# A change to a kernel

A Trainium2 kernel in raw Bass. Each change is traced through the code before it is run; then its result is given, and at the end why.

## The inputs

From the reference program:

~~~python
kernel_name = 'mk_conv_preact_d2_conv_nhwc256_9af07e'
~~~

The reference program's inputs, by name, type and shape:

~~~text
x: float32 [16, 112, 112, 256]
L0_conv_kernel: float32 [3, 3, 256, 1]
L1_conv_ca_w1: float32 [16, 256]
L1_conv_ca_w2: float32 [256, 16]
L1_conv_lsa_w: float32 [7, 7, 2, 1]
L1_conv_A: float32 [1, 16]
L1_conv_d_w: float32 [1, 1]
L1_conv_d_b: float32 [1]
L1_conv_B_w: float32 [16, 1]
L1_conv_B_b: float32 [16]
L1_conv_C_w: float32 [16, 1]
L1_conv_C_b: float32 [16]
L1_conv_bn_gamma: float32 [256]
L1_conv_bn_beta: float32 [256]
~~~

## The kernel

This version passes the check below. Parts that the changes do not touch are left out, as marked.

~~~python
import concourse.bass as bass
from concourse import mybir
from contextlib import ExitStack
def binary_conv_then_gated_ssm_block(
    nc: bass.Bass,
    x_d: bass.AP,
    conv_k_d: bass.AP,
    w1_d: bass.AP,
    w2_d: bass.AP,
    lsa_d: bass.AP,
    A_d: bass.AP,
    d_w_d: bass.AP,
# ... lines 13 to 20 left out
):
# ... lines 22 to 26 left out
    AX = mybir.AxisListType.X
    P = 128
    NB, H, W, C = x_d.shape
    HW = H * W
    NJ = C // P
    GS = C // 32
    RS = 16
    NS = H // RS
    SP = RS * W
    NT = SP // P
    TG = NT // 2
    TP = TG * P
    RT = TP // W
    HB = RT // 2 * W
    NTILE = NS * NJ * 2
    H2 = H // 2
    HP, WP = H2 + 2, W + 2
    PACK = 64.0
    HALF = (PACK + 1) / 2
    ROUND = 1.5 * 2 ** 23 * PACK
# ... lines 47 to 51 left out
    NPQ = HW // P
    TC = 1024
    NQB = -(-NT // 4)
    EPS = 1e-5
    assert HB * 2 == TP and NT % 2 == 0 and NB % GI == 0
    x1_d = nc.dram_tensor("x1_scratch", (NB, NJ, P, HW), fp32, kind="Internal").ap()
    feat_d = nc.dram_tensor("feat_scratch", (2, NB, HW), fp32, kind="Internal").ap()
    ssm_d = nc.dram_tensor("ssm_scratch", (NGRP, 3, GI, HW), fp32, kind="Internal").ap()
    y_d = nc.dram_tensor("y_scratch", (NGRP, 2 * GI, HW), fp32, kind="Internal").ap()
    bands_d = nc.dram_tensor("bands_scratch", (H, KS * 2 * H), fp32, kind="Internal").ap()
    gate_d = nc.dram_tensor("gate_scratch", (3, NB, HW), bf16, kind="Internal").ap()
    ctx = ExitStack()
    with ctx:
        def sb(name, shape, dt=fp32):
            return ctx.enter_context(nc.sbuf_tensor(name, shape, dt))
        def pb(name, shape, dt=fp32):
            return ctx.enter_context(nc.psum_tensor(name, shape, dt))
# ... lines 69 to 74 stand in the diff
        xc = [sb(f"xc{b}", [P, NJ, SP]) for b in range(2)]
        xg = [xc[b // 2][:, :, :].rearrange("p j n -> p (j n)")[:, b % 2 * SP:(b % 2 + 1) * SP].rearrange(
# ... lines 77 to 79 left out
        signs_raw = sb("signs", [P, NJ * HP * WP], bf16)
        signs = signs_raw[:, :].rearrange("p (j h w) -> p j h w", j=NJ, h=HP)
        border = sb("border", [P, NJ])
        hsum = sb("hsum", [P, SP])
        squares = hsum[:, 0:SP // 2].bitcast(bf16)
        SQ = TP // 4
        srow = [hsum[:, SP // 2 + b * 2 * SQ:SP // 2 + (b + 1) * 2 * SQ].rearrange("p (a n) -> p a n", a=2)
                for b in range(2)]
        scratch = sb("scratch", [P, 4 * TP], fp16)
        packed, low_p = ([scratch[:, (2 * k + b) * TP:(2 * k + b + 1) * TP] for b in range(2)] for k in range(2))
# ... lines 90 to 94 left out
        groups = sb("groups", [P, P])
# ... lines 96 to 98 left out
        w1 = sb("w1", [P, NJ, NRED])
        w2 = sb("w2", [NRED, C])
        xsum_p = sb("xsum_p", [P, NJ, 2 * NS])
        x1max_p = sb("x1max_p", [P, NJ, 2 * NS])
        x1sq_p = sb("x1sq_p", [P, NJ, NS])
        xsum = sb("xsum", [P, NJ])
        mean0 = sb("mean0", [P, NJ])
        nmean0 = sb("nmean0", [P, NJ])
        st = sb("st", [P, 16, NJ])
        fc_in = sb("fc_in", [P, NJ, 2])
        hid2 = sb("hid2", [NRED, 2])
        hid = sb("hid", [NRED, 1])
        cur = sb("cur", [P, 2, NJ])
# ... lines 112 to 114 left out
        pmax = sb("pmax", [P, 2 * NS * TG])
        pmax_rows = sb("pmax_rows", [2 * NS * TG, P])
# ... lines 117 to 120 left out
        turn = bank[0:2]
        tile_ps = bank[2]
        max_ps = [bank[3][:, 0:512], bank[3][:, 512:1024]]
        grp_ps = tile_ps[:, 1008:1008 + NJ]
        st_ps = tile_ps[:, 1000:1000 + 2 * NJ]
        hid_ps = tile_ps[0:NRED, 960:962]
        gate_ps = tile_ps[:, 980:980 + NJ]
        x_strips = x_d.rearrange("b h w c -> b (h w) c")
# ... lines 129 to 131 left out
        NU = H2 // RT
        assert NU == NS and NTILE == 4 * NU and NU >= 4
# ... lines 134 to 143 stand in the diff
        class Steps:
            def __init__(self, eng, done, base):
# ... lines 146 to 167 left out
        x_in = [sem(f"x_in{b}") for b in range(3)]
        turned = sem("turned")
        evacuated = sem("evacuated")
        xsum_made = sem("xsum_made")
        grp_made = sem("grp_made")
        mean_steps = sem("mean_steps")
        sign_steps = sem("sign_steps")
        signs_made = sem("signs_made")
# ... lines 176 to 179 left out
        squared = sem("squared")
        stored = [[sem(f"stored{u}_{j}") for j in range(NJ)] for u in range(NU)]
# ... lines 182 to 191 left out
        gexp_in = sem("gexp_in")
# ... lines 193 to 205 left out
        SIGN_STEPS = 2 * NJ + NJ * NU
        ST1, ST2, ST3, ST5, ST6 = 7, 6, 8, 1, 6
        ST_STEPS = ST1 + ST2 + ST3 + ST5 + ST6
        NP = 2 * NU
        NRED_STEPS = 2 * NP
# ... lines 211 to 233 stand in the diff
                def load_next_g(i, c):
                    sp.wait_ge(maxed, i * NP + c - 3)
                    sp.wait_ge(summed, i * NP + c - 3)
                    load_g(i, c)
# ... lines 238 to 244 stand in the diff
                                 srow[s % 2][0:P:32, :, :]).then_inc(sum_out[s % 2], 16)
                def max_out(i):
# ... lines 247 to 249 left out
                for dst, src in ((kraw, conv_k_d), (w1, w1_d), (w2, w2_d), (gammas, gamma_d), (betas, beta_d)):
                    sp.dma_start(dst[:], src).then_inc(params_in, 16)
                for p in range(3):
                    load_x(0, p)
                sp.dma_start(lsa[:, :], lsa_d.broadcast_to([H, KS * KS * 2])).then_inc(lsa_in, 16)
                for p in range(3, NP):
                    load_next_x(0, p)
# ... lines 257 to 265 left out
                def image(i):
                    more, channels = i + 1 < NB, i >= 1
                    if more:
                        sp.wait_ge(turned, i * NTILE + NTILE)
                        for p in range(3):
                            load_x(i + 1, p)
# ... lines 272 to 274 left out
                    if channels:
                        for u in range(NU):
                            for j in range(NJ):
                                sp.wait_ge(stored[u][j], i * 16)
                        if i == 1:
                            sp.wait_ge(bands_out, 16)
                        if i >= 2:
                            sp.wait_ge(maxed, (i - 1) * NP)
                            sp.wait_ge(summed, (i - 1) * NP)
                        for c in range(4):
                            load_g(i - 1, c)
# ... lines 286 to 301 stand in the diff
                        sums_out(i - 1, 4)
                for i in range(NB):
# ... lines 304 to 310 left out
                for u in range(NU):
                    for j in range(NJ):
                        sp.wait_ge(stored[u][j], 16 * NB)
                sp.wait_ge(feats_out, 16 * NB + 1)
                for b in range(2):
                    sp.wait_ge(sum_out[b], NB * 16 * turns(b, 2, NS) + 1)
            @block.gpsimd
            def _(pool):
# ... lines 319 to 322 left out
                steps(nc.gpsimd.memset(groups[:, :], 1.0))
                view = groups[:, :].rearrange("p (g c) -> p g c", c=GS)
                steps(nc.gpsimd.affine_select(out=view, in_=view, compare_op=ALU.is_ge, fill=0.0,
                                              base=0, pattern=[[-GS, P // GS], [0, GS]], channel_multiplier=1))
                steps(nc.gpsimd.affine_select(out=view, in_=view, compare_op=ALU.is_ge, fill=0.0,
                                              base=GS - 1, pattern=[[GS, P // GS], [0, GS]], channel_multiplier=-1))
# ... lines 329 to 335 left out
            @block.scalar
            def _(act):
# ... lines 338 to 350 stand in the diff
                def pack(i, k, first):
                    u, j = divmod(k, NJ)
                    act.wait_ge(convolved, i * (NU * NJ) + k + 1)
                    if not (first and k < 2):
                        act.wait_ge(added, i * NTILE + 2 * k - 2)
                    nc.scalar.activation(packed[k % 2].rearrange("p (b n) -> p b n", b=2),
                                         banks(turn[k % 2], HB), ACT.Identity, bias=border[:, j:j + 1],
                                         accum_out=packsum_p[:, j, u:u + 1]).then_inc(unpack_in, 1)
                def square(i, u, j, first):
# ... lines 360 to 366 stand in the diff
                    act.wait_ge(var_made, i + 1)
                    nc.scalar.activation(st[:, 6, :], st[:, 5, :], ACT.Ln).then_inc(ln_made, 1)
# ... lines 369 to 373 left out
                def gate_exp(i):
                    act.wait_ge(gexp_in, i + 1)
                    nc.scalar.activation(st[:, 12, :], st[:, 11, :], ACT.Exp).then_inc(gexp_made, 1)
                def apply_gate(i, c, resident=False):
# ... lines 378 to 380 left out
                    if resident and c >= 4:
                        act.wait_ge(maxed, i * NP + c - 3)
                        act.wait_ge(summed, i * NP + c - 3)
                    if not resident:
                        act.wait_ge(g_in[b], i * (16 * turns(b, 4, NP)) + 16 * (c // 4 + 1))
                    for j in range(NJ):
                        src = xt[:, j, c * TP:(c + 1) * TP] if resident else xg[b][:, j, :]
                        ins = nc.scalar.activation(xg[b][:, j, :], src, ACT.Identity, bias=gbias[:, j:j + 1],
# ... lines 389 to 394 left out
                def average(i, c):
                    s, b = c // 2, c // 2 % 2
                    act.wait_ge(summed, i * NP + c + 1)
                    if c % 2 == 0:
# ... lines 399 to 416 stand in the diff
                        if h == 1 and i >= 2:
# ... lines 418 to 420 left out
                        if h == 0 and channels:
# ... lines 422 to 424 left out
                        if h == 1 and channels:
                            gate_exp(i - 1)
                        if h >= 3 and channels:
# ... lines 428 to 434 stand in the diff
                        average(i - 1, 9)
                    evacuate_next(2)
                    evacuate_next(3)
# ... lines 438 to 448 stand in the diff
                        apply_gate(i - 1, 13)
# ... lines 450 to 458 left out
                for c in range(NP):
# ... lines 460 to 462 left out
                average(NB - 1, NP - 1)
                max_rows(NB - 1)
            @block.vector
            def _(dve):
# ... lines 467 to 469 left out
                steps(nc.vector.tensor_scalar(kval[:, :, :], kraw[:, :, :], 0.0, 4.0, ALU.is_ge, ALU.mult))
                steps(nc.vector.tensor_scalar(kval[:, :, :], kval[:, :, :], -2.0, None, ALU.add))
                steps(nc.vector.tensor_reduce(border[:, :], kval[:, :, :], AX, ALU.add))
# ... lines 473 to 478 left out
                for dh in range(KS):
                    for m in range(2 * KS):
# ... lines 481 to 485 left out
                        else:
                            dve.wait_ge(band_steps, n - 2 * KS + 1)
                            ins = nc.vector.scalar_tensor_tensor(
                                bands0[:, dw, k, :], shifts[:, dh:dh + H], lsa[:, at:at + 1], bands0[:, dw, k, :],
                                ALU.mult, ALU.add)
                        ins.then_inc(band_steps, 1)
                def sums_of_x(i):
                    dve.wait_ge(evacuated, i * NTILE + NTILE)
                    nc.vector.tensor_reduce(xsum[:, :], xsum_p[:, :, :], AX, ALU.add).then_inc(xsum_made, 1)
                def mean_of_x(i):
                    steps = Steps(dve, mean_steps, i * 2)
# ... lines 497 to 522 stand in the diff
                    b = k % 2
                    base = i * (3 * NU * NJ) + 3 * k
                    dve.wait_ge(unpack_in, i * (NU * NJ) + k + 1)
                    nc.vector.tensor_scalar(low_p[b], packed[b], ROUND, ROUND, ALU.add, ALU.subtract
                                            ).then_inc(unpack_steps, 1)
                    dve.wait_ge(unpack_steps, base + 1)
                    nc.vector.tensor_tensor(packed[b], packed[b], low_p[b], ALU.subtract).then_inc(unpack_steps, 1)
                    nc.vector.tensor_scalar(low_p[b], low_p[b], 1.0 / PACK, 0.0, ALU.mult, ALU.add,
# ... lines 531 to 537 stand in the diff
                m1, e2, d, var, rs, t, xmean = (st[:, k, :] for k in (2, 3, 4, 5, 7, 8, 10))
                def image_sums(i):
                    steps = Steps(dve, st_steps, i * ST_STEPS)
                    dve.wait_ge(added, i * NTILE + NTILE)
                    steps(nc.vector.tensor_reduce(st[:, 9, :], x1max_p[:, :, :], AX, ALU.max))
                    steps(nc.vector.tensor_reduce(t, packsum_p[:, :, :], AX, ALU.add))
                    steps(nc.vector.tensor_tensor(t, t, xsum[:, :], ALU.add))
                    dve.wait_ge(unpack_steps, i * (3 * NU * NJ) + 3 * NU * NJ)
                    steps(nc.vector.tensor_reduce(st[:, 15, :], lowsum_p[:, :, :], AX, ALU.add))
                    steps(nc.vector.scalar_tensor_tensor(st[:, 0, :], st[:, 15, :], 1.0 - PACK, t, ALU.mult, ALU.add))
                    steps(nc.vector.tensor_copy(xmean, mean0[:, :]))
                    if i >= 1:
                        reduce_blocks(i - 1, 10)
                    dve.wait_ge(squared, i * (NS * NJ) + NS * NJ)
                    steps(nc.vector.tensor_reduce(st[:, 1, :], x1sq_p[:, :, :], AX, ALU.add))
                    dve.sem_inc(sums_made, 1)
                    assert steps.n == ST1
                def image_variance(i):
                    steps = Steps(dve, st_steps, i * ST_STEPS + ST1)
                    dve.wait_ge(st_made, i + 1)
                    steps(nc.vector.tensor_scalar(m1, st_ps[:, 0:NJ], 1.0 / (GS * HW), None, ALU.mult))
                    steps(nc.vector.tensor_scalar(e2, st_ps[:, NJ:2 * NJ], 1.0 / (GS * HW), None, ALU.mult))
                    steps(nc.vector.tensor_tensor(d, m1, xmean, ALU.subtract))
                    steps(nc.vector.tensor_tensor(d, d, d, ALU.mult))
                    steps(nc.vector.tensor_tensor(var, e2, d, ALU.subtract))
                    steps(nc.vector.tensor_scalar(var, var, 0.0, EPS, ALU.max, ALU.add))
                    dve.sem_inc(var_made, 1)
                    assert steps.n == ST2
                def attention_inputs(i):
# ... lines 567 to 570 left out
                    steps(nc.vector.tensor_scalar(t, t, -0.5, 1.5, ALU.mult, ALU.add))
                    steps(nc.vector.tensor_tensor(rs, rs, t, ALU.mult))
                    steps(nc.vector.scalar_tensor_tensor(t, st[:, 0, :], 1.0 / HW, m1, ALU.mult, ALU.subtract))
# ... lines 574 to 578 left out
                def gate_argument(i):
# ... lines 580 to 582 left out
                    dve.sem_inc(gexp_in, 1)
                    assert steps.n == ST5
                def image_gate(i):
                    steps = Steps(dve, st_steps, i * ST_STEPS + ST1 + ST2 + ST3 + ST5)
                    dve.wait_ge(gexp_made, i + 1)
                    steps(nc.vector.tensor_scalar(st[:, 13, :], st[:, 12, :], 1.0, None, ALU.add))
# ... lines 589 to 596 left out
                def max_halves(i, c):
                    dve.wait_ge(gated, i * NP + c + 1)
# ... lines 599 to 602 left out
                def reduce_blocks(i, c):
# ... lines 604 to 606 left out
                    for q in range(2):
                        t0, t1 = 4 * q, min(4 * q + 4, TG)
                        dve.wait_ge(max_turned, i * NRED_STEPS + 2 * c + q + 1)
                        nc.vector.tensor_reduce(pmax[:, c * TG + t0:c * TG + t1],
                                                max_ps[q][:, 0:(t1 - t0) * P].rearrange("p (t c) -> p t c", c=P),
                                                AX, ALU.max).then_inc(reduced, 1)
                sums_of_x(0)
                mean_of_x(0)
                for h in range(4):
                    make_signs(0, h // 2, h % 2)
                def image(i):
                    more, channels = i + 1 < NB, i >= 1
                    for h in range(NP):
                        u, j = divmod(h, NJ)
                        if u + 2 < NU:
                            make_signs(i, u + 2, j)
                        if h >= 4 and channels:
                            max_halves(i - 1, h - 4)
                        if h >= 5 and channels:
# ... lines 626 to 629 left out
                        if h == 0 and channels:
                            gate_argument(i - 1)
                        if h == 1 and channels:
                            image_gate(i - 1)
# ... lines 634 to 644 stand in the diff
                        max_halves(i - 1, 11)
                        max_halves(i - 1, 12)
                    attention_inputs(i)
                    if channels:
# ... lines 649 to 658 left out
                for c in range(NP):
                    if c + 1 < NP:
                        max_halves(NB - 1, c + 1)
                    reduce_blocks(NB - 1, c)
            @block.tensor
            def _(pe):
# ... lines 665 to 675 stand in the diff
                    for t in range(TG):
                        ins = nc.tensor.transpose(turned_ps(n)[:, t * P:(t + 1) * P],
                                                  xin[b][:, t, j * P:(j + 1) * P], ident[:, :])
                    ins.then_inc(turned, 1)
# ... lines 680 to 689 stand in the diff
                    pe.wait_ge(fc_in_made, i + 1)
                    for j in range(NJ):
# ... lines 692 to 699 left out
                def channel_sums(i, c):
                    pe.wait_ge(gated, i * NP + c + 1)
# ... lines 702 to 707 left out
                def blocks_back(i, c):
                    pe.wait_ge(maxed, i * NP + c + 1)
                    if c == 0 and i >= 1:
                        pe.wait_ge(rows_made, i)
                    for q in range(2):
                        if c >= 1:
                            pe.wait_ge(reduced, i * NRED_STEPS + 2 * c + q - 1)
                        for t in range(4 * q, min(4 * q + 4, TG)):
# ... lines 716 to 719 left out
                for n in range(NTILE):
                    turn_tile(0, n, n == 0)
# ... lines 722 to 726 left out
                def channels_late(i, c):
                    pe.wait_ge(averaged, i * NP + c)
                    channel_sums(i, c)
                    blocks_back(i, c)
                def image(i):
# ... lines 732 to 749 stand in the diff
                                r = u * RT + b * (RT // 2) + dh
                                moving = signs[:, j, r:r + RT // 2, dw:dw + W]
                                ins = nc.tensor.matmul(turn[h % 2][:, b * 512:b * 512 + HB], taps[:, j, t, :],
                                                       moving, start=t == 0, stop=t == 8)
                        ins.then_inc(convolved, 1)
                        if h == 0:
# ... lines 756 to 758 left out
                            if channels:
                                hidden(i - 1)
                        if h == 1:
                            if channels:
                                gate(i - 1)
                            if i >= 2:
                                channels_late(i - 2, NP - 1)
                        if h == 3 and i >= 2:
                            max_rows(i - 2)
                        if h >= 5 and channels:
# ... lines 769 to 779 stand in the diff
                        turn_next(1)
                    if channels:
                        channels_late(i - 1, 9)
                    turn_next(2)
# ... lines 784 to 794 stand in the diff
                    channels_late(NB - 2, c)
                max_rows(NB - 2)
                hidden(NB - 1)
                gate(NB - 1)
                for c in range(NP):
                    pe.wait_ge(averaged, (NB - 1) * NP + (c if c >= 9 else c - 1))
# ... lines 801 to 804 left out
        NQ = HW // KP
# ... lines 806 to 814 left out
        NROW = 3
        rows = [stage[:, (4 + k) * TC:(5 + k) * TC] for k in range(NROW)]
# ... lines 817 to 819 left out
        WQ = W + KS - 1
        GW = GI * W
        signs32 = signs_raw[0:H, :].bitcast(fp32)
        fpad = [signs32[:, k * NB * WQ:(k + 1) * NB * WQ].rearrange("p (b w) -> p b w", w=WQ) for k in range(2)]
        s_out = signs32[:, 2 * NB * WQ:2 * NB * WQ + NB * W]
# ... lines 825 to 829 left out
        chunks = [(k, g, c0, min(TC, HW - c0)) for k, g in enumerate(order) for c0 in range(0, HW, TC)]
# ... lines 831 to 863 left out
        IB = max(1, 512 // W)
# ... lines 865 to 867 left out
        with nc.Block() as block:
            @block.sync
            def _(sp):
# ... lines 871 to 874 left out
                def load_rows(n):
# ... lines 876 to 879 left out
                    sp.dma_start(rows[b][0:KR, 0:w],
# ... lines 881 to 893 left out
                def load_y(k):
                    done = (k + 1) * NCG
                    for b in range(2):
                        sp.wait_ge(y_out[b], 16 * turns(b, 2, done))
                    if k >= 1:
                        sp.wait_ge(split_made, k)
                    for q in range(2):
                        sp.dma_start(y_in[q].rearrange("h (b w) -> h b w", w=W),
                                     y_d[order[k], q * GI:(q + 1) * GI, :].rearrange("b (h w) -> h b w", w=W)
                                     ).then_inc(y_back, 16)
                def store_gates(k):
                    g = order[k]
                    sp.wait_ge(split_made, k + 1)
                    for q in range(3):
                        sp.dma_start(gate_d[q, g * GI:(g + 1) * GI, :].rearrange("b (h w) -> h b w", w=W),
                                     split[:, q, :].rearrange("h (b w) -> h b w", w=W)).then_inc(gates_out, 16)
# ... lines 910 to 912 left out
                for k in range(2):
                    sp.dma_start(fpad[k][:, :, PAD:PAD + W],
                                 feat_d[k, :, :].rearrange("b (h w) -> h b w", w=W)).then_inc(conv_in, 16)
# ... lines 916 to 940 left out
            def _(act):
# ... lines 942 to 948 left out
                for b in range(NSB):
                    k = min(IB, NB - b * IB)
                    ins = nc.scalar.activation(s_out[:, b * IB * W:(b * IB + k) * W],
                                               s_bank[b // 2][0:H, (b % 2) * 512:(b % 2) * 512 + k * W],
# ... lines 953 to 977 left out
            def _(dve):
# ... lines 979 to 981 left out
                nc.vector.tensor_reduce(states[:, :], ident[:, :].rearrange("p (s i) -> p i s", i=GI), AX, ALU.add
# ... lines 983 to 993 left out
                steps(nc.vector.tensor_scalar(z_px, m_px, dcol[:, 0:1], dcol[:, 1:2], ALU.mult, ALU.add))
                steps(nc.vector.scalar_tensor_tensor(e_px, z_px, -1.0, z_px, ALU.mult, ALU.min))
                dve.wait_ge(delta_act, 1)
                steps(nc.vector.tensor_scalar(u_px, e_px, 1.0, None, ALU.add))
                steps(nc.vector.scalar_tensor_tensor(e_px, u_px, -1.0, e_px, ALU.add, ALU.subtract))
                dve.wait_ge(delta_act, 2)
                steps(nc.vector.tensor_tensor(l_px, l_px, e_px, ALU.subtract))
                steps(nc.vector.scalar_tensor_tensor(l_px, z_px, 0.0, l_px, ALU.max, ALU.add))
                steps(nc.vector.tensor_tensor(u_px, l_px, m_px, ALU.mult))
                steps(nc.vector.tensor_tensor(e_px, u_px, m_px, ALU.mult))
                def scan(n):
# ... lines 1005 to 1011 left out
                    nc.vector.tensor_tensor_scan(hs[n % 2][:, 0:w], decay[n % ND][:, 0:w], dx_ps[n % 2][0:R, 0:w],
                                                 0.0 if c0 == 0 else hs[(n - 1) % 2][:, TC - 1:TC],
                                                 ALU.mult, ALU.add).then_inc(scanned, 1)
                YS = 7
                def join_y(k):
# ... lines 1017 to 1019 left out
                    y0 = y_in[0].rearrange("h (b w) -> h b w", w=W)
# ... lines 1021 to 1125 left out
        with nc.Block() as block:
            @block.sync
            def _(sp):
# ... lines 1129 to 1131 left out
                def step(it, more):
                    for n in range(NN):
                        if n < NS or more:
# ... lines 1135 to 1148 left out
            def _(act):
                act.sem_inc(squared3, Q3)
                with act.Fori(0, NIT) as it:
                    for n in range(NN):
                        for j in range(NJ):
                            act.wait_ge(u_made3, it * (2 * NN) + 2 * n + j + 1 + U3)
                            u = xc[n % 2][:, j, :]
                            nc.scalar.activation(u, u, ACT.Square,
# ... lines 1157 to 1162 left out
            def _(dve):
                dve.sem_inc(u_made3, U3)
                with dve.Fori(0, NIT) as it:
                    for n in range(NN):
# ... lines 1167 to 1172 left out
                        for j in range(NJ):
                            dve.wait_ge(squared3, it * (2 * NN) + 2 * (n - 2) + j + 1 + Q3)
                            nc.vector.scalar_tensor_tensor(
                                fours(xc[n % 2][:, j, :]), fours(slots[s][:, j, :]), curs[:, h, j:j + 1],
                                gate_ps3[n % 2], ALU.add, ALU.mult,
                                accum_out=g1_p[:, j, s:s + 1]).then_inc(u_made3, 1)
                        if s == NS - 1:
                            dve.wait_ge(squared3, it * (2 * NN) + 2 * (n + 1) + Q3)
                            dve.wait_ge(u_made3, it * (2 * NN) + 2 * (n + 1) + U3)
                            for k, t in ((0, g1_p), (1, g2_p)):
                                nc.vector.tensor_reduce(bnsum[:, bass.ds(it * 2 + h, 1), k * NJ:(k + 1) * NJ],
                                                        t[:, :, :].rearrange("p (o j) s -> p o j s", o=1),
                                                        AX, ALU.add).then_inc(reduced3, 1)
                steps = Steps(dve, bn_steps, 0)
                dve.wait_ge(reduced3, 2 * NB)
                count = 1.0 / (NB * HW)
# ... lines 1189 to 1192 left out
                steps(nc.vector.tensor_reduce(bn[:, 0:2, :].rearrange("p a j -> p (a j)"),
                                              wsum[:, :, :].rearrange("p b k -> p k b"), AX, ALU.add))
                mean, e2, t, var, rs = (bn[:, k, :] for k in (0, 1, 2, 3, 5))
                steps(nc.vector.tensor_scalar(bn[:, 0:2, :], bn[:, 0:2, :], count, None, ALU.mult))
                steps(nc.vector.tensor_tensor(t, mean, mean, ALU.mult))
                steps(nc.vector.tensor_tensor(var, e2, t, ALU.subtract))
                steps(nc.vector.tensor_scalar(var, var, 0.0, EPS, ALU.max, ALU.add))
# ... lines 1200 to 1203 left out
                steps(nc.vector.tensor_scalar(t, t, -0.5, 1.5, ALU.mult, ALU.add))
# ... lines 1205 to 1207 left out
                steps(nc.vector.tensor_tensor(t, mean, scale, ALU.mult))
# ... lines 1209 to 1229 left out
        with nc.Block() as block:
            @block.sync
            def _(sp):
                for s in range(NS):
                    sp.sem_inc(arrived4[s], 32)
                def step(it, more):
                    for n in range(NN):
                        h, s = divmod(n, NS)
                        sp.wait_ge(staged, it * (NN * TG) + (n + 1) * TG + E4)
                        sp.dma_start(out_strips[image_at(it, h), s * SP:(s + 1) * SP, :].rearrange("(p t) c -> p t c", t=NT),
                                     outs[n % 2][:, :, :]).then_inc(written[n % 2], 16)
                        if n < NS or more:
# ... lines 1242 to 1250 left out
            def _(pe):
# ... lines 1252 to 1258 left out
                def step(it, more):
                    for n in range(NN):
                        if n + 2 < NN or more:
                            spread(it, n + 2)
                        pe.wait_ge(x2_made, it * (2 * NN) + 2 * (n + 1) + X4)
                        for k in range(TG):
                            if k != 3:
                                pe.wait_ge(staged, it * (NN * TG) + n * TG + (k if k > 3 else k + 1))
# ... lines 1267 to 1278 left out
            def _(act):
# ... lines 1280 to 1282 left out
                def relu(it, n):
                    h = n // NS % 2
                    for j in range(NJ):
                        act.wait_ge(u_made4, it * (2 * NN) + 2 * n + j + 1)
                        u = xc[n % 2][:, j, :]
                        nc.scalar.activation(u, u, ACT.Relu, bias=bn[:, 7, j:j + 1],
                                             scale=curs[:, h, NJ + j:NJ + j + 1]).then_inc(relu_made, 1)
                relu(0, 0)
                def step(it, more):
                    for n in range(NN):
                        if n + 1 < NN or more:
                            relu(it, n + 1)
                        act.wait_ge(written[n % 2], it * (16 * NS) + 16 * (n // 2) + W4)
                        for k in range(TG):
                            act.wait_ge(turned4, it * (NN * TG) + n * TG + k + 1)
# ... lines 1298 to 1305 left out
            def _(dve):
                def make_u(it, n, first=False):
# ... lines 1308 to 1315 left out
                    for j in range(NJ):
                        nc.vector.scalar_tensor_tensor(
                            fours(xc[n % 2][:, j, :]), fours(slots[s][:, j, :]), curs[:, h, j:j + 1],
                            gate_ps4, ALU.add, ALU.mult).then_inc(u_made4, 1)
                dve.sem_inc(x2_made, X4)
                make_u(0, 0, True)
                def step(it, more):
                    for n in range(NN):
                        if n + 1 < NN or more:
                            make_u(it, n + 1)
                        for j in range(NJ):
# ... lines 1327 to 1329 left out
                            nc.vector.tensor_tensor(x1, u, x1, ALU.add).then_inc(x2_made, 1)
# ... lines 1331 to 1335 left out
def kernel(**inputs):
    import numpy as np
    import concourse.bacc as bacc
    from concourse.bass_utils import run_bass_kernel_spmd
    a = {name: np.asarray(value) for name, value in inputs.items()}
    C = a["x"].shape[3]
    halves = lambda v: v.reshape(C // 128, 128, -1).transpose(1, 0, 2)
    arrays = {
# ... lines 1344 to 1353 left out
        "C_w": a["L1_conv_C_w"],
        "C_b": a["L1_conv_C_b"],
# ... lines 1356 to 1362 stand in the diff
        args.append(nc.dram_tensor(name, v.shape, mybir.dt.from_np(v.dtype), kind="ExternalInput").ap())
    out = nc.dram_tensor("out_dram", a["x"].shape, mybir.dt.float32, kind="ExternalOutput").ap()
    binary_conv_then_gated_ssm_block(nc, *args, out)
    return run_bass_kernel_spmd(nc, [arrays], core_ids=[0]).results[0]["out_dram"]
~~~

## The check

Each version is built for the chip and then run in the instruction-level simulator with its race detector on. The run must end, and the outputs must be finite and agree with the reference within bounds. A version can fail by a data race, a semaphore race, a deadlock, NaN or inf, wrong values, a read of memory that it has not written, or a refusal by the build. The simulator fills memory that was never written with NaN and refuses most reads of bytes that still belong to an earlier tile. The race detector takes semaphore waits and drains, with what follows from them, as order. Queue order serves between TensorE's matmuls and transposes, except in the row-tile case below; on another engine it does not order a compute instruction's write after an earlier compute instruction's read, whatever the distance. It also counts as data races, when nothing orders them, two engines on one PSUM bank and 32-partition quadrant, reads included; two matmuls from different row tiles of one tiling mode into one bank and quadrant; and two Pool instructions in which different Q7 cores both read or both write the same 16 partitions, the cores being counted from each operand's start partition. A wait on an engine's compute instruction covers its earlier compute instructions. Most reads of SBUF or PSUM bytes last written under another tensor's name are refused, padding included.

## Change 1, to the kernel above

~~~diff
--- before.py
+++ after.py
@@ -69,6 +69,7 @@
         def sem(name):
             return ctx.enter_context(nc.semaphore(name))
         xt = sb("xt", [P, NJ, HW])
+        last_unit = sb("last_unit", [P, NJ, 2, TP])
         stage = sb("stage", [P, 4 * SP])
         xin = [stage[:, b * SP:(b + 1) * SP].rearrange("p (t c) -> p t c", c=C) for b in range(3)]
         xm = [stage[:, 3 * SP + b * TP:3 * SP + (b + 1) * TP] for b in range(2)]
@@ -134,10 +135,16 @@
         def unit_px(u, part):
             p0 = part * H2 * W + u * TP
             return p0, p0 + TP
-        def unit_part(j, u, part):
+        def beside(i, u):
+            return u == NU - 1 and (NB - 1 - i) % 2 == 1
+        def unit_part(i, j, u, part):
+            if beside(i, u):
+                return last_unit[:, j, part, :]
             p0, p1 = unit_px(u, part)
             return xt[:, j, p0:p1]
-        def unit(j, u):
+        def unit(i, j, u):
+            if beside(i, u):
+                return last_unit[:, j, :, :]
             return xt[:, j, :].rearrange("p (a n) -> p a n", a=2)[:, :, u * TP:(u + 1) * TP]
         def banks(t, n):
             return t.rearrange("p (b n) -> p b n", n=512)[:, :, 0:n]
@@ -211,23 +218,26 @@
         def sum_ps(c):
             return (tile_ps if c >= 11 else turn[0 if c >= 9 else c % 2])[:, 0:SQ]
         def tile(n):
-            u, part, j = n // 4, n // 2 % 2, n % 2
-            return (u, j, part) if u == NU - 1 else (u, part, j)
+            u, part, j = (n // 4 - 1) % NU, n // 2 % 2, n % 2
+            return (u, j, part) if n >= NTILE - 4 else (u, part, j)
+        def pair(k):
+            return (k - 2) % NP
         rows_ps = max_ps[1][0:2 * NS * TG, 384:384 + P]
         def turned_ps(n):
-            return turn[1] if n >= 4 * (NU - 2) and n % 2 else tile_ps
+            return turn[1] if n >= NTILE - 4 and n % 2 else tile_ps
         def turns(b, ring, n):
             return (n + ring - 1 - b) // ring
         with nc.Block() as block:
             @block.sync
             def _(sp):
-                def load_x(i, p):
+                def load_x(i, k):
+                    p = pair(k)
                     p0, p1 = unit_px(p // 2, p % 2)
-                    sp.dma_start(xin[p % 3], x_strips[i, p0:p1, :].rearrange("(p t) c -> p t c", t=TG)
-                                 ).then_inc(x_in[p % 3], 16)
-                def load_next_x(i, p):
-                    sp.wait_ge(turned, i * NTILE + 2 * (p - 3) + 2)
-                    load_x(i, p)
+                    sp.dma_start(xin[k % 3], x_strips[i, p0:p1, :].rearrange("(p t) c -> p t c", t=TG)
+                                 ).then_inc(x_in[k % 3], 16)
+                def load_next_x(i, k):
+                    sp.wait_ge(turned, i * NTILE + 2 * (k - 3) + 2)
+                    load_x(i, k)
                 def load_g(i, c):
                     sp.dma_start(xg[c % 4], x1_d[i, :, :, c * TP:(c + 1) * TP].rearrange("j c n -> c j n")
                                  ).then_inc(g_in[c % 4], 16)
@@ -238,7 +248,7 @@
                 def store(i, u, j):
                     sp.wait_ge(added, i * NTILE + 4 * u + 2 * j + 2)
                     sp.dma_start(x1_d[i, j, :, :].rearrange("c (a n) -> c a n", a=2)[:, :, u * TP:(u + 1) * TP],
-                                 unit(j, u)).then_inc(stored[u][j], 16)
+                                 unit(i, j, u)).then_inc(stored[u][j], 16)
                 def sums_out(i, s):
                     sp.wait_ge(averaged, i * NP + 2 * s + 2)
                     sp.dma_start(feat_d[0, i, s * SP:(s + 1) * SP].rearrange("(a q n) -> q a n", a=2, q=4),
@@ -286,16 +296,14 @@
                     for h in range(NP):
                         if h >= 1:
                             store(i, (h - 1) // 2, (h - 1) % 2)
-                        if h >= 4 and more:
-                            load_next_x(i + 1, h - 1)
+                        if h >= 3 and more:
+                            load_next_x(i + 1, h)
                         if h >= 5 and channels:
                             load_next_g(i - 1, h - 1)
                         if h == 4 and i >= 2:
                             max_out(i - 2)
                         if h >= 6 and h % 2 == 0 and channels:
                             sums_out(i - 1, (h - 6) // 2)
-                    if more:
-                        load_next_x(i + 1, NP - 1)
                     store(i, NU - 1, NJ - 1)
                     if channels:
                         load_next_g(i - 1, NP - 1)
@@ -338,13 +346,14 @@
                 nc.scalar.preload_act_table_set("natural_log_exp_and_others")
                 for b in range(2):
                     act.sem_inc(sum_out[b], 1)
-                def evacuate(i, n, reuse):
+                def evacuate(i, n):
                     u, part, j = tile(n)
-                    if reuse:
-                        act.wait_ge(stored[u][j], i * 16)
-                        act.wait_ge(squared, (i - 1) * NP + NJ * u + j + 1)
+                    ago = 2 if u == NU - 1 else 1
+                    if i >= ago:
+                        act.wait_ge(stored[u][j], (i - ago + 1) * 16)
+                        act.wait_ge(squared, (i - ago) * NP + NJ * u + j + 1)
                     act.wait_ge(turned, i * NTILE + n + 1)
-                    dst = unit_part(j, u, part).rearrange("c (p t) -> c p t", t=TG)
+                    dst = unit_part(i, j, u, part).rearrange("c (p t) -> c p t", t=TG)
                     src = turned_ps(n)[:, 0:TP].rearrange("c (t p) -> c p t", t=TG)
                     nc.scalar.activation(dst, src, ACT.Identity,
                                          accum_out=xsum_p[:, j, 2 * u + part:2 * u + part + 1]).then_inc(evacuated, 1)
@@ -360,7 +369,7 @@
                     act.wait_ge(added, i * NTILE + 4 * u + 2 * j + 2)
                     if not (first and u == 0 and j == 0):
                         act.wait_ge(squared, i * (NU * NJ) + u * NJ + j)
-                    nc.scalar.activation(squares.rearrange("p (a n) -> p a n", a=2), unit(j, u),
+                    nc.scalar.activation(squares.rearrange("p (a n) -> p a n", a=2), unit(i, j, u),
                                          ACT.Square, bias=nmean0[:, j:j + 1],
                                          accum_out=x1sq_p[:, j, u:u + 1]).then_inc(squared, 1)
                 def inverse_deviation(i):
@@ -399,18 +408,18 @@
                         act.wait_ge(sum_out[b], i * (16 * turns(b, 2, NS)) + 16 * (s // 2) + 1)
                     nc.scalar.activation(srow[b][:, c % 2, :], sum_ps(c), ACT.Identity).then_inc(averaged, 1)
                 for n in range(NTILE):
-                    evacuate(0, n, False)
+                    evacuate(0, n)
                 def image(i):
                     first, more, channels = i == 0, i + 1 < NB, i >= 1
                     for h in range(NP):
                         u, j = divmod(h, NJ)
-                        if h >= 4 and more:
-                            evacuate(i + 1, 2 * (h - 4), True)
+                        if h >= 2 and more:
+                            evacuate(i + 1, 2 * (h - 2))
                         pack(i, h, first)
                         if h >= 5 and channels:
                             average(i - 1, h - 5)
-                        if h >= 4 and more:
-                            evacuate(i + 1, 2 * (h - 4) + 1, True)
+                        if h >= 2 and more:
+                            evacuate(i + 1, 2 * (h - 2) + 1)
                         if h == 0 and i >= 2:
                             average(i - 2, 11)
                             average(i - 2, 12)
@@ -428,7 +437,7 @@
                             apply_gate(i - 1, h - 3)
                     def evacuate_next(n):
                         if more:
-                            evacuate(i + 1, 4 * (NU - 2) + n, True)
+                            evacuate(i + 1, NTILE - 4 + n)
                     evacuate_next(0)
                     evacuate_next(1)
                     if channels:
@@ -438,11 +447,7 @@
                     if channels:
                         average(i - 1, 10)
                     square(i, NU - 1, 0, first)
-                    evacuate_next(4)
-                    evacuate_next(5)
                     square(i, NU - 1, 1, first)
-                    evacuate_next(6)
-                    evacuate_next(7)
                     if channels:
                         apply_gate(i - 1, 11)
                         apply_gate(i - 1, 12)
@@ -497,26 +502,26 @@
                     dve.wait_ge(grp_made, i + 1)
                     steps(nc.vector.tensor_scalar(mean0[:, :], grp_ps, 1.0 / (GS * HW), None, ALU.mult))
                     steps(nc.vector.tensor_scalar(nmean0[:, :], mean0[:, :], -1.0, None, ALU.mult))
-                def compare(dst, rows_of, j, op1, v):
-                    r0, r1 = rows_of
-                    return nc.vector.tensor_scalar(dst, xt[:, j, r0 * W:r1 * W].rearrange("p (h w) -> p h w", w=W),
-                                                   mean0[:, j:j + 1], v, ALU.is_ge, op1)
+                def x_rows(i, j, u, part, r0, r1):
+                    return unit_part(i, j, u, part).rearrange("p (h w) -> p h w", w=W)[:, r0:r1, :]
+                def compare(dst, x, j, op1, v):
+                    return nc.vector.tensor_scalar(dst, x, mean0[:, j:j + 1], v, ALU.is_ge, op1)
                 def make_signs(i, u, j):
                     base = i * SIGN_STEPS + (2 * NJ + NJ * u + j if u else 3 * j)
                     if u == 0:
                         row = signs[:, j, 0:1, 1:1 + W]
-                        compare(row, (H2 - 1, H2), j, ALU.mult, PACK).then_inc(sign_steps, 1)
+                        compare(row, x_rows(i, j, NU - 1, 0, RT - 1, RT), j, ALU.mult, PACK).then_inc(sign_steps, 1)
                         dve.wait_ge(sign_steps, base + 1)
                         nc.vector.tensor_scalar(row, row, 0.5, None, ALU.add)
-                        compare(signs[:, j, HP - 1:HP, 1:1 + W], (H2, H2 + 1), j, ALU.add, PACK / 2
+                        compare(signs[:, j, HP - 1:HP, 1:1 + W], x_rows(i, j, 0, 1, 0, 1), j, ALU.add, PACK / 2
                                 ).then_inc(sign_steps, 1)
                         base = base + 2
                     r0 = u * RT
                     rows = signs[:, j, 1 + r0:1 + r0 + RT, 1:1 + W]
-                    compare(rows, (H2 + r0, H2 + r0 + RT), j, ALU.mult, PACK).then_inc(sign_steps, 1)
+                    compare(rows, x_rows(i, j, u, 1, 0, RT), j, ALU.mult, PACK).then_inc(sign_steps, 1)
                     dve.wait_ge(sign_steps, base + 1)
                     nc.vector.scalar_tensor_tensor(
-                        rows, xt[:, j, r0 * W:(r0 + RT) * W].rearrange("p (h w) -> p h w", w=W),
+                        rows, x_rows(i, j, u, 0, 0, RT),
                         mean0[:, j:j + 1], rows, ALU.is_ge, ALU.add).then_inc(signs_made, 1)
                 def add_convolution(i, u, j):
                     k = 2 * u + j
@@ -531,7 +536,7 @@
                                             accum_out=lowsum_p[:, j, u:u + 1]).then_inc(unpack_steps, 1)
                     for part, conv in enumerate((packed[b], low_p[b])):
                         hold(dve, unpack_steps, base + 2 + part)
-                        px = unit_part(j, u, part)
+                        px = unit_part(i, j, u, part)
                         nc.vector.tensor_tensor_reduce(
                             out=px, in0=conv, in1=px, scale=1.0, scalar=-3.0e38, op0=ALU.add, op1=ALU.max,
                             accum_out=x1max_p[:, j, 2 * u + part:2 * u + part + 1]).then_inc(added, 1)
@@ -634,11 +639,14 @@
                     if channels:
                         max_halves(i - 1, 10)
                         reduce_blocks(i - 1, 9)
+                    if more:
+                        sums_of_x(i + 1)
+                    if more:
+                        mean_of_x(i + 1)
+                        make_signs(i + 1, 0, 0)
                     image_sums(i)
                     if more:
-                        sums_of_x(i + 1)
-                        mean_of_x(i + 1)
-                        for h in range(4):
+                        for h in range(1, 4):
                             make_signs(i + 1, h // 2, h % 2)
                     image_variance(i)
                     if channels:
@@ -665,11 +673,11 @@
                 pe.wait_ge(consts_made, 8)
                 def turn_tile(i, n, first=False):
                     u, part, j = tile(n)
-                    p = 2 * u + part
-                    b = p % 3
+                    k = (2 * u + part + 2) % NP
+                    b = k % 3
                     if j == 0:
-                        pe.wait_ge(x_in[b], i * (16 * turns(b, 3, NP)) + 16 * (p // 3 + 1))
-                    if n > 4 * (NU - 2):
+                        pe.wait_ge(x_in[b], i * (16 * turns(b, 3, NP)) + 16 * (k // 3 + 1))
+                    if n > NTILE - 4:
                         pe.wait_ge(evacuated, i * NTILE + n - 1)
                     elif not first:
                         pe.wait_ge(evacuated, i * NTILE + n)
@@ -680,10 +688,8 @@
                 def group_sums(i):
                     pe.wait_ge(xsum_made, i + 1)
                     nc.tensor.matmul(grp_ps, groups[:, :], xsum[:, :], start=True, stop=True).then_inc(grp_made, 1)
-                def stat_sums(i, more):
+                def stat_sums(i):
                     pe.wait_ge(sums_made, i + 1)
-                    if more:
-                        pe.wait_ge(xsum_made, i + 2)
                     nc.tensor.matmul(st_ps, groups[:, :], st[:, 0:2, :].rearrange("p a j -> p (a j)"),
                                      start=True, stop=True).then_inc(st_made, 1)
                 def hidden(i):
@@ -732,18 +738,20 @@
                     first, more, channels = i == 0, i + 1 < NB, i >= 1
                     for h in range(NP):
                         u, j = divmod(h, NJ)
-                        n = 2 * (h - 4)
+                        n = 2 * (h - 2)
                         pe.wait_ge(signs_made, i * NP + 2 * min(u + 1, NU - 1) + j + 1)
                         if not (first and h < 2):
                             pe.wait_ge(unpack_in, i * NP + h - 1)
                         if h == 0 and i >= 2:
                             pe.wait_ge(averaged, (i - 2) * NP + 11)
-                        if h == 4 and i >= 2:
+                        if h == 2 and i >= 2:
                             pe.wait_ge(averaged, (i - 2) * NP + NP)
+                        if h == 2 and channels:
+                            pe.wait_ge(gexp_in, i)
                         if h >= 6 and channels:
                             pe.wait_ge(averaged, (i - 1) * NP + h - 5)
                         for t in range(9):
-                            if t == 5 and h >= 4 and more:
+                            if t == 5 and h >= 2 and more:
                                 turn_tile(i + 1, n)
                             dh, dw = divmod(t, 3)
                             for b in range(2):
@@ -769,11 +777,11 @@
                             pe.wait_ge(unpack_in, i * NP + h)
                             channel_sums(i - 1, h - 5)
                             blocks_back(i - 1, h - 5)
-                        if h >= 4 and more:
+                        if h >= 2 and more:
                             turn_tile(i + 1, n + 1)
                     def turn_next(n):
                         if more:
-                            turn_tile(i + 1, 4 * (NU - 2) + n)
+                            turn_tile(i + 1, NTILE - 4 + n)
                     if channels or more:
                         turn_next(0)
                         pe.wait_ge(unpack_in, i * NP + NP)
@@ -784,11 +792,9 @@
                     turn_next(3)
                     if channels:
                         channels_late(i - 1, 10)
-                    for n in range(4, 8):
-                        turn_next(n)
-                    stat_sums(i, more)
                     if more:
                         group_sums(i + 1)
+                    stat_sums(i)
                 for i in range(NB):
                     image(i)
                 for c in range(11, NP):
@@ -1356,7 +1362,7 @@
         "gamma": halves(a["L1_conv_bn_gamma"])[:, :, 0],
         "beta": halves(a["L1_conv_bn_beta"])[:, :, 0],
     }
-    nc = bacc.Bacc("TRN2", target_bir_lowering=False, num_devices=1)
+    nc = bacc.Bacc("TRN2", target_bir_lowering=False, num_devices=1, dynamic_dma_scratch_size=4096)
     args = []
     arrays = {f"{name}_dram": np.ascontiguousarray(v) for name, v in arrays.items()}
     for name, v in arrays.items():
~~~

### Trace

1. The diff, hunk by hunk.
 - `last_unit` [P, NJ, 2, TP] is a new SBUF tensor.
 - `beside`, `unit_part` and `unit` gain an image index. Unit NU-1 alternates between `xt` and `last_unit`.
 - `tile`, `pair`, `turned_ps`, `load_x` and `load_next_x` rotate the order, so unit NU-1 goes first.
 - `store`, `square` and `evacuate` take the image. `evacuate` waits on `stored` and `squared` one or two images back.
 - SP issues `load_next_x(i + 1, h)` from h = 3.
 - ACT evacuates from h = 2. The last four `evacuate_next` calls go.
 - `make_signs` reads through `x_rows`, and `add_convolution` through the new `unit_part`.
 - DVE runs `sums_of_x(i + 1)`, `mean_of_x(i + 1)` and one `make_signs` before `image_sums(i)`. These touch `xsum`, `mean0`, `nmean0` and `signs`.
 - PE: `turn_tile` indices change, tiles start at h = 2 with a new `gexp_in` wait, `group_sums(i + 1)` comes before `stat_sums(i)`, and the `xsum_made` wait goes.
 - `dynamic_dma_scratch_size=4096` is passed to the builder.

2. Space. The printed numbers (bank split, `average(i - 1, 9)`, `apply_gate(i - 1, 13)`) fit H = W = 112, so NU = 7, NP = 14, NTILE = 28, TP = 896. `last_unit` takes 2*2*896*4 = 14336 bytes per partition. The scratch, normally 16 KiB by the Trainium skill's SBUF page, drops to 4096 and frees 12288. The net growth is 2048 bytes. Several tensors are in left-out lines, so the total cannot be formed. No refusal is shown.

3. Tile and pair order. n = 0..3 gives u = 6, n = 4..7 gives u = 0, and n = 24..27 gives u = 5. `pair(0)` = 12, `pair(1)` = 13, `pair(2)` = 0, `pair(13)` = 11. In `turn_tile`, k = (2u + part + 2) % 14 gives 0 and 1 for u = 6, and 12 and 13 for u = 5. Tile 24 (part 0, j 0) waits for load 12 and tile 25 (part 1, j 0) for load 13, so each pair is awaited at its j = 0 tile. `load_next_x(i, 13)` waits for 22 tiles, so pair 10, the last holder of `xin[1]`, is consumed. This closes.

4. Does a transpose overwrite a PSUM tile still being read? Tile 25 goes to `turn[1]` after `unpack_in` i*NP + 14, when conv 13 has been read. Tile 26 waits `evacuated` 25 (tile 24 read) and tile 27 waits 26 (tile 25 read). Tile 0 now runs at h = 2. It waits `averaged` (i-2)*NP + NP for the channel sums in `tile_ps`, and `gexp_in` >= i for `gate_argument(i - 1)`. That is issued by DVE at h = 0 and fed by PE's `gate(i - 1)` at h = 1, so the wait can be met. The inner lines of `gate_argument` are left out, but `dve.sem_inc(gexp_in, 1)` follows its steps. Closed on the printed lines.

5. Does `evacuate` overwrite live x? For i+1, u = 6, it waits `stored[6][j]` >= i*16 and `squared` >= (i-1)*NP + 13 + j. This covers image i-1, the last holder of that buffer, because `beside` alternates. For u = 0 at h = 4 (n = 4) the requirement is image i's store and square, at the same h as before. Tiles 24 and 25 need only `stored[5][0]`. The final image has (NB-1-i) = 0, so it lies wholly in `xt`, where the resident `apply_gate` reads it. This closes.

6. Is there a cycle at h = 2 or 3? SP at h = 3 waits for tiles 0 and 1, which PE transposes at h = 2 from load 0, issued at the image's start. PE tile 1 waits for ACT's `evacuate(i + 1, 0)`, which needs only old stores. At the tail, PE issues `group_sums(i + 1)` before `stat_sums(i)`, matching DVE's new order: mean first, then `sums_made`. No cycle on the printed lines.

7. `x_rows` shapes. Row H2-1 = 55 is unit 6, part 0, local row 48 + 7. Row H2 is unit 0, part 1, row 0. Each slice is [P, 1, W], as the old compare used. `last_unit` is written by `evacuate` under its own name before any read. Fine.

8. Now the moved DVE block. Old order: `image_sums(i)`, which contains `dve.wait_ge(squared, i * (NS * NJ) + NS * NJ)`, then `sums_of_x(i + 1)` and `mean_of_x(i + 1)`. New order: sums and mean of image i+1 first. `mean_of_x` writes `mean0[:, :]` and `nmean0[:, :]`, each a single [P, NJ] buffer. Who still reads image i's `nmean0`? ACT does: `square(i, NU - 1, 0, first)` and `square(i, NU - 1, 1, first)` use `bias=nmean0[:, j:j + 1]`.

9. Does anything order those squares before the write? With i = 0, ACT's tail is `evacuate_next(0..3)`, then square (6,0), then square (6,1). DVE's `sums_of_x(1)` waits `evacuated` >= 56, reached at `evacuate_next(3)`, before both squares in ACT's queue. `mean_of_x(1)` then waits `grp_made` >= 2. PE's `group_sums(1)` waits only `xsum_made` >= 2 on top of its earlier work, and none of those waits reaches the last two squares. With channels, `channels_late(i - 1, 10)` waits `averaged` for c = 9, and `gated` for c = 10, whose `apply_gate` falls at h = 13; both precede the squares.

10. In the other direction, do the squares follow the write? Square (6,1) waits `added` 28 and `squared` 13. Both come from work issued before `mean_of_x(1)`, or from ACT itself, so no edge runs from the `nmean0` write to the square. A read on ACT and a write on DVE of the same bytes are unordered. By the Trainium skill's architecture page the engines run in parallel and synchronise only through semaphores, so this is a race on every image with a successor.

11. Values as well. `image_sums(i)` adds `xsum[:, :]` into the sum of x1 and copies `xmean` from `mean0[:, :]`. Both now hold image i+1's numbers. The variance subtracts (m1 - xmean)^2 from an e2 centred on image i's mean, so the statistics of every image but the last are also wrong. No copy is kept anywhere in the printed lines.

12. Remaining place: `make_signs(i + 1, 0, 0)` rewrites `signs` early. DVE has already waited for the last pack in `add_convolution`, so the convolutions of image i have been read. It closes.

13. Weighing. Buffers, slots and PSUM banks hold. The certain fault is the unordered DVE write of `nmean0` against ACT's last two squares, first met at the end of image 0. The stale-sum fault would show only in the final outputs. Forecast: the race detector reports a data race.

Verdict before the run: it fails with a data race (chance of passing: 3 in 100).

### Result

The version failed with a data race.

~~~text
RaceCondition: Single-core race (core 0)
WRITE(nmean0) without proper synchronization with prior op READ(nmean0) which is Activation instruction #83, but this WRITE is only synchronized with Activation instructions through #82.
Prior Instruction I-2255 : ACT Activation wait:S[squared]>=12 out=[dt.bfloat16@hsum_set:[[3584, 128], [1, 1792]], dt.float32@x1sq_p_set+6:[[14, 128], [1, 1]]] in=[dt.float32@last_unit_set:[[3584, 128], [1, 1792]], dt.float32@nmean0_set:[[2, 128], [1, 1]], 1, 0] func=ActivationFunctionType.Square  update:S[squared]++1
Current Instruction I-6966 : DVE TensorScalarPtr wait:S[mean_steps]>=3 out=[dt.float32@nmean0_set:[[2, 128], [1, 2]]] in=[dt.float32@mean0_set:[[2, 128], [1, 2]], -1] op0=AluOpType.mult reverse0=False op1=AluOpType.bypass reverse1=False apply_transpose=False is_tensor_scalar_addr=False is_scalar_tensor_tensor=False is_tensor_tensor_scan=False negate_second_output=False  update:S[mean_steps]++1
~~~

## Trying a fix

Steps 8 to 10 found this fault: I-6966 is the `nmean0` write of `mean_of_x(1)`, and Activation #83 is I-2255, image 0's `square` on `last_unit`. Step 11 adds `xsum` and `mean0`. All three need one slot per image parity, which keeps the early mean.

~~~diff
--- before.py
+++ after.py
@@ -103,7 +103,7 @@
         x1max_p = sb("x1max_p", [P, NJ, 2 * NS])
         x1sq_p = sb("x1sq_p", [P, NJ, NS])
-        xsum = sb("xsum", [P, NJ])
-        mean0 = sb("mean0", [P, NJ])
-        nmean0 = sb("nmean0", [P, NJ])
+        xsum = sb("xsum", [P, 2, NJ])
+        mean0 = sb("mean0", [P, 2, NJ])
+        nmean0 = sb("nmean0", [P, 2, NJ])
         st = sb("st", [P, 16, NJ])
         fc_in = sb("fc_in", [P, NJ, 2])
@@ -371,5 +371,5 @@
                         act.wait_ge(squared, i * (NU * NJ) + u * NJ + j)
                     nc.scalar.activation(squares.rearrange("p (a n) -> p a n", a=2), unit(i, j, u),
-                                         ACT.Square, bias=nmean0[:, j:j + 1],
+                                         ACT.Square, bias=nmean0[:, i % 2, j:j + 1],
                                          accum_out=x1sq_p[:, j, u:u + 1]).then_inc(squared, 1)
                 def inverse_deviation(i):
@@ -497,31 +497,31 @@
                 def sums_of_x(i):
                     dve.wait_ge(evacuated, i * NTILE + NTILE)
-                    nc.vector.tensor_reduce(xsum[:, :], xsum_p[:, :, :], AX, ALU.add).then_inc(xsum_made, 1)
+                    nc.vector.tensor_reduce(xsum[:, i % 2, :], xsum_p[:, :, :], AX, ALU.add).then_inc(xsum_made, 1)
                 def mean_of_x(i):
                     steps = Steps(dve, mean_steps, i * 2)
                     dve.wait_ge(grp_made, i + 1)
-                    steps(nc.vector.tensor_scalar(mean0[:, :], grp_ps, 1.0 / (GS * HW), None, ALU.mult))
-                    steps(nc.vector.tensor_scalar(nmean0[:, :], mean0[:, :], -1.0, None, ALU.mult))
+                    steps(nc.vector.tensor_scalar(mean0[:, i % 2, :], grp_ps, 1.0 / (GS * HW), None, ALU.mult))
+                    steps(nc.vector.tensor_scalar(nmean0[:, i % 2, :], mean0[:, i % 2, :], -1.0, None, ALU.mult))
                 def x_rows(i, j, u, part, r0, r1):
                     return unit_part(i, j, u, part).rearrange("p (h w) -> p h w", w=W)[:, r0:r1, :]
-                def compare(dst, x, j, op1, v):
-                    return nc.vector.tensor_scalar(dst, x, mean0[:, j:j + 1], v, ALU.is_ge, op1)
+                def compare(dst, x, i, j, op1, v):
+                    return nc.vector.tensor_scalar(dst, x, mean0[:, i % 2, j:j + 1], v, ALU.is_ge, op1)
                 def make_signs(i, u, j):
                     base = i * SIGN_STEPS + (2 * NJ + NJ * u + j if u else 3 * j)
                     if u == 0:
                         row = signs[:, j, 0:1, 1:1 + W]
-                        compare(row, x_rows(i, j, NU - 1, 0, RT - 1, RT), j, ALU.mult, PACK).then_inc(sign_steps, 1)
+                        compare(row, x_rows(i, j, NU - 1, 0, RT - 1, RT), i, j, ALU.mult, PACK).then_inc(sign_steps, 1)
                         dve.wait_ge(sign_steps, base + 1)
                         nc.vector.tensor_scalar(row, row, 0.5, None, ALU.add)
-                        compare(signs[:, j, HP - 1:HP, 1:1 + W], x_rows(i, j, 0, 1, 0, 1), j, ALU.add, PACK / 2
+                        compare(signs[:, j, HP - 1:HP, 1:1 + W], x_rows(i, j, 0, 1, 0, 1), i, j, ALU.add, PACK / 2
                                 ).then_inc(sign_steps, 1)
                         base = base + 2
                     r0 = u * RT
                     rows = signs[:, j, 1 + r0:1 + r0 + RT, 1:1 + W]
-                    compare(rows, x_rows(i, j, u, 1, 0, RT), j, ALU.mult, PACK).then_inc(sign_steps, 1)
+                    compare(rows, x_rows(i, j, u, 1, 0, RT), i, j, ALU.mult, PACK).then_inc(sign_steps, 1)
                     dve.wait_ge(sign_steps, base + 1)
                     nc.vector.scalar_tensor_tensor(
                         rows, x_rows(i, j, u, 0, 0, RT),
-                        mean0[:, j:j + 1], rows, ALU.is_ge, ALU.add).then_inc(signs_made, 1)
+                        mean0[:, i % 2, j:j + 1], rows, ALU.is_ge, ALU.add).then_inc(signs_made, 1)
                 def add_convolution(i, u, j):
                     k = 2 * u + j
@@ -547,9 +547,9 @@
                     steps(nc.vector.tensor_reduce(st[:, 9, :], x1max_p[:, :, :], AX, ALU.max))
                     steps(nc.vector.tensor_reduce(t, packsum_p[:, :, :], AX, ALU.add))
-                    steps(nc.vector.tensor_tensor(t, t, xsum[:, :], ALU.add))
+                    steps(nc.vector.tensor_tensor(t, t, xsum[:, i % 2, :], ALU.add))
                     dve.wait_ge(unpack_steps, i * (3 * NU * NJ) + 3 * NU * NJ)
                     steps(nc.vector.tensor_reduce(st[:, 15, :], lowsum_p[:, :, :], AX, ALU.add))
                     steps(nc.vector.scalar_tensor_tensor(st[:, 0, :], st[:, 15, :], 1.0 - PACK, t, ALU.mult, ALU.add))
-                    steps(nc.vector.tensor_copy(xmean, mean0[:, :]))
+                    steps(nc.vector.tensor_copy(xmean, mean0[:, i % 2, :]))
                     if i >= 1:
                         reduce_blocks(i - 1, 10)
@@ -688,5 +688,5 @@
                 def group_sums(i):
                     pe.wait_ge(xsum_made, i + 1)
-                    nc.tensor.matmul(grp_ps, groups[:, :], xsum[:, :], start=True, stop=True).then_inc(grp_made, 1)
+                    nc.tensor.matmul(grp_ps, groups[:, :], xsum[:, i % 2, :], start=True, stop=True).then_inc(grp_made, 1)
                 def stat_sums(i):
                     pe.wait_ge(sums_made, i + 1)
~~~

`mean_of_x(i + 1)` now writes the slot last read for image i-1, whose squares `image_sums(i - 1)` has already awaited through `squared`. `image_sums(i)` reads image i's own sum and mean. `group_sums` still precedes `stat_sums`, and `sums_made` still follows the DVE read of `grp_ps`. The data grow by 8 bytes per partition in each of three tensors. A left-out use of a two-dimensional `mean0`, or a later fault in the rotated tiles, remains possible; a pass is likely. Chance of passing: 80 in 100.

The patched version passed the check.

The run confirms that the build takes the wider tensors and that the check finds no race or wrong value in it; the patched version was not run on a chip. The patch cures the fault: image i's mean and sum survive in their own slots, and no wait is added. It gives up only the 24 bytes per partition forecast, before any padding. The `xsum` and `mean0` hunks follow from the code; no run tested them alone.

## Why change 1 failed

The rule is the check's, in its message: a write needs synchronisation with the prior read. Before change 1, `image_sums(i)` stood ahead of `mean_of_x(i + 1)`, and its `dve.wait_ge(squared, i * (NS * NJ) + NS * NJ)` protected the bias. By the Trainium skill's architecture page engines order only through semaphores, so a chip could use image 1's mean in image 0's squares (not run).

The trace in hindsight. The forecast was right. Steps 8 and 9 decided it and hold. The result confirms the shapes inferred in step 2: 3584 words per partition in `last_unit`.

Step 1's "gain" is false for `beside`, which the diff adds as a new function. Step 3's "pair 10" is false: it is load 10, and `pair(10)` is 8. Step 5's "need only `stored[5][0]`" is false: `evacuate` also waits `squared` and `turned`. Step 6's "needs only old stores" is false in the same way: `evacuate(i + 1, 0)` also waits `turned` for tile 0 and, from i = 1 on, image i-1's `squared`; these close no cycle on the printed lines. Step 7's "local row 48 + 7" is false: the local row is 7, and 55 is the row of the half.

Step 12 rests on `add_convolution` calls in left-out lines, and step 4 partly on the unseen lines of `gate_argument`. Step 11's second fault was not reached by the failing run; the patched version lacks it, since `image_sums` reads `xsum` and `mean0` at `i % 2`.

To carry over. When a block that rewrites a buffer is moved ahead of another block on its engine, check which wait inside the skipped block covered the other engines' last reads, and which later reads still need the old value.
